# A change to a kernel

A Trainium2 kernel in raw Bass. Each change is traced through the code before it is run; then its result is given, and at the end why.

## The inputs

The reference program's inputs, by name, type and shape:

~~~text
x: float32 [625, 1024]
src: int32 [20625]
dst: int32 [20625]
edge_type_8: int32 [20625]
L0_gnn_weight: float32 [8, 1024, 1024]
L0_gnn_root: float32 [1024, 1024]
L0_gnn_bias: float32 [1024]
L0_gnn_w_gate: float32 [2048, 1024]
L0_gnn_b_gate: float32 [1024]
L0_ffn_weight_int8: int8 [1024, 1024]
L0_ffn_weight_scale: float32 [1024, 1]
L0_ffn_bias: float32 [1024]
L1_gnn_W: float32 [1024, 1024]
L1_gnn_b: float32 [1024]
L1_ffn_router_w: float32 [1024, 8]
L1_ffn_w1: float32 [8, 1024, 256]
L1_ffn_b1: float32 [8, 256]
L1_ffn_w2: float32 [8, 256, 1024]
L1_ffn_b2: float32 [8, 1024]
L1_ffn_sw1: float32 [1024, 256]
L1_ffn_sb1: float32 [256]
L1_ffn_sw2: float32 [256, 1024]
L1_ffn_sb2: float32 [1024]
~~~

## The kernel

This version passes the check below. Parts that the changes do not touch are left out, as marked.

~~~python
from contextlib import ExitStack
import numpy as np
import concourse.bass as bass
from concourse import mybir
F32 = mybir.dt.float32
F32R = mybir.dt.float32r
BF16 = mybir.dt.bfloat16
I32 = mybir.dt.int32
I8 = mybir.dt.int8
ALU = mybir.AluOpType
ACT = mybir.ActivationFunctionType
AX = mybir.AxisListType.X
N, D, R, E = 625, 1024, 8, 20625
P, C = 125, 5
NPAD = 626
# ... lines 16 to 22 left out
ACCN = 128 * 25008
EARLIER = 1024.0
# ... lines 25 to 34 stand in the diff
NB = 8
WINDOWS = (0, 4)
HALF = (slice(0, 512), slice(512, D))
# ... lines 38 to 40 left out
    def up(self, *events):
        self.n += self.step
        for ev in events:
            self.value_of[ev] = (self.sem, self.n)
        return self.sem, self.step
# ... lines 46 to 48 left out
    def wait_ge(self, sem, value):
        if self.had.get(id(sem), 0) < value:
            self.had[id(sem)] = value
            self.e.wait_ge(sem, value)
# ... lines 53 to 61 left out
class Banks:
# ... lines 63 to 65 left out
        self.turn, self.held, self.freed, self.of = 0, {}, [()] * NB, {}
    def take(self, name, *freed):
        while self.turn % NB in self.held.values():
            self.turn += 1
        b = self.turn % NB
        self.turn += 1
        self.held[name] = self.of[name] = b
        old = self.freed[b]
        self.freed[b] = freed or old
        return b, old
    def drop(self, *names):
        for name in names:
            del self.held[name]
def gnn_ffn_kernel(nc, x, src, dst, typ, w_root, w_rel, w_gate, w_gnn, w_e1, w_e2, w_s1, w_s2, w_int8,
                   rbias, gbias, wscale, fbias, nbias, router, b1, b2, out):
    hd = nc.dram_tensor("h_scratch", (R, 2, 128, C * 1024), F32, kind="Internal").ap()
    xed = nc.dram_tensor("xe_scratch", (NSP, D), F32, kind="Internal").ap()
# ... lines 83 to 88 left out
    with ExitStack() as ctx:
        def sb(name, shape, dt, where=ctx):
            return where.enter_context(nc.sbuf_tensor(name, shape, dt))
        phx = ExitStack()
        ZX = sb("ZX", [P, C, D], F32, phx)
        XLw = sb("XL", [128, C, D], F32, phx)
        phx.close()
# ... lines 96 to 102 stand in the diff
        xTh = sb("xTh", [128, 8, NPAD], F32R)
        xTl = sb("xTl", [128, 8, NPAD], F32R)
        sb("holex", [128, 2 * C * D - 16 * NPAD], F32)
        Uw = sb("U", [128, C, D], F32)
# ... lines 107 to 109 left out
        EOs = sb("EOs", [HC, 3, D], F32, phx)
# ... lines 111 to 114 left out
        BAw = sb("BA", [128, D], F32)
        BBw = sb("BB", [128, D], F32)
        U, XL, BA, BB = Uw[0:P], XLw[0:P], BAw[0:P], BBw[0:P]
        ident = sb("ident", [128, 128], F32)
        identb = sb("identb", [128, 128], BF16)
        onesf = sb("onesf", [128, 128], F32)
# ... lines 121 to 130 left out
        triu = sb("triu", [128, 128], F32)
        wt8 = sb("wt8", [P, 8], F32)
        dms = sb("dms", [P, 2 * C], F32)
        dms7 = sb("dms7", [P, 1], F32)
# ... lines 135 to 139 left out
        ps = ctx.enter_context(nc.psum_tensor("ps", [128, NB, 512], F32))
# ... lines 141 to 160 left out
        Z = sb("Z", [128, ACCN // 2048], F32, ph0)
# ... lines 162 to 172 left out
        X = sb("X", [P, C, D], F32, ph3)
# ... lines 174 to 184 left out
        gh = sb("gh", [P, C, D], F32R, ph5)
        gl = sb("gl", [P, C, D], F32R, ph5)
        ph5.close()
        ph6 = ExitStack()
        S7 = sb("S7", [HC, 2, N], F32R, ph6)
        ph6.close()
# ... lines 191 to 211 stand in the diff
        value_of, counts, known = {}, [], []
        def count(name, step=1):
            counts.append(Count(ctx.enter_context(nc.semaphore(name)), value_of, step))
            return counts[-1]
        def at(*event):
            return value_of[event] if known else value_of.get(event, (None, 0))
        product = count("products_done")
        a_hi, v_lo, p_lo = count("act_high_parts"), count("dve_low_parts"), count("pool_low_parts")
        a_row, v_row, p_row = count("act_done"), count("dve_done"), count("pool_done")
        a_out, v_out = count("act_evicted"), count("dve_evicted")
# ... lines 222 to 227 left out
        d_zero, d_slot = count("adj_zeroed", 16), count("slots_zeroed", 16)
        d_kr = [count(f"key_rows{i}", 16) for i in range(4)]
        d_acc = count("adj_added", 16)
        d_he = [count(f"h_out{i}", 16) for i in range(NHE)]
        d_adj = [count(f"adj_in{i}", 16) for i in range(2)]
        d_h = [count(f"h_in{i}", 16) for i in range(RT)]
# ... lines 234 to 239 stand in the diff
        d_g = [count(f"expert_back{i}", 16) for i in range(2 * C)]
        d_out = count("out_stored", 16)
        banks = Banks()
# ... lines 243 to 252 left out
        for hf in range(2):
# ... lines 254 to 260 left out
        for hf in range(2):
# ... lines 262 to 268 left out
        for n in range(8):
            if n < 6:
                group(w_e1[n + 1], 128, *[("e1", n + 1, t) for t in range(4)])
            group(w_e2[n], 128, *[("e2", n, t // 2, t % 2) for t in range(4)])
            if n == 6:
# ... lines 274 to 280 stand in the diff
        def high_parts(e, on, to, split):
            for i in range(split[0], min(to, len(tiles))):
# ... lines 283 to 288 left out
                e.copy(h, s).then_inc(*a_hi.up(("hi", i)))
# ... lines 290 to 295 left out
                    e.tensor_tensor(l, s, h.bitcast(F32), ALU.subtract).then_inc(*own.up(("lo", i)))
            split[0] = max(split[0], min(to, len(tiles)))
        adj_zeros = [accd.rearrange("(p a b) o -> p a (b o)", p=128, a=16)[:, a, :] for a in range(16)]
        zeros = []
# ... lines 300 to 309 left out
        adjacency = lambda r: accd[0:DUMMY, :].rearrange("(c p f) o -> p c (f o)", c=C, p=128)[:, :, r * N:(r + 1) * N]
        acr = [a[:].rearrange("p (c i) -> p c i", c=C) for a in acb]
        keep = [sm[:, 7, :], sm[:, 4, :]]
        whole, rest = whole_[:, 0:C, 0:N], rest_[:, 0:C, 0:N]
# ... lines 314 to 320 stand in the diff
            for r0, r1 in ((0, 128),) if c < C - 1 else ((0, 112), (112, P)):
                e.dma_start(to[r0:r1, c, :], x[c * P + r0:c * P + r1, :]).then_inc(*landed.up(*([event] if r1 >= P else [])))
        h_last = [("h_out", R - 1, hf, c) for hf in range(2) for c in range(C)]
        def sync(e, on):
            def load(g):
                source, rows, n = groups[g]
                name = next(k for k, i in tile.items() if tiles[i][0] == g)
                if g >= 2:
                    for i in range(len(tiles)):
                        if tiles[i][0] == g - 2:
                            on.wait_ge(*at("hi", i))
                            on.wait_ge(*at("lo", i))
                if name[0] == "gate" and g <= tiles[tile["gate", 0, 4]][0]:
                    on.wait_ge(*at("zx copied", 1))
                if g in (tiles[tile["e1", 2, 0]][0], tiles[tile["e2", 0, 0, 0]][0]):
                    on.wait_ge(*at("slots_in", 0, 1))
                e.dma_start(stage[0:rows, g % 2, 0:n * 512], source).then_inc(*d_group[g % 2].up(("loaded", g)))
            first = lambda *name: tiles[tile[name]][0]
            for i, a in enumerate((src, dst, typ)):
                e.dma_start(er[i][:], a.rearrange("(p t) -> p t", p=TK)).then_inc(*d_edge.up(("edges",)))
            x_rows(e, Uw, 0, d_x[0], ("x", 0))
            load(0)
            x_rows(e, Uw, 2, d_x[2], ("x", 2))
            x_rows(e, Uw, 4, d_x[4], ("x", 4))
# ... lines 345 to 350 stand in the diff
                if r >= 2:
                    on.wait_ge(*at("adj", r - 2))
                    on.wait_ge(*at("total", max(r - 2, 1)))
                e.dma_start(acr[r % 2], adjacency(r)).then_inc(*d_adj[r % 2].up(("acb", r)))
            def h_in(r, hf):
                for k in range(C):
# ... lines 357 to 359 left out
                    e.dma_start(ring[:, i % RT, :, :].bitcast(F32).rearrange("p a n -> p (a n)"), h_part(r, hf, k)).then_inc(*d_h[i % RT].up(("lo", i)))
            for g in range(2, first("gate", 0, 0)):
                load(g)
                if 12 <= g < 12 + len(zeros):
                    on.wait_ge(*at("Z"))
                    e.dma_start(*zeros[g - 12]).then_inc(*d_slot.up(("slot zero",)))
# ... lines 366 to 389 left out
            e.dma_start(BAw[:], wscale.partition_broadcast(128)).then_inc(*d_ba.up(("wscale",)))
            e.dma_start(BBw[:], fbias.partition_broadcast(128)).then_inc(*d_bb.up(("fbias",)))
            load(first("gnn", 1, 0))
# ... lines 393 to 404 stand in the diff
                    for hf in range(2):
                        on.wait_ge(*at("eo", n, j, hf))
                    e.dma_start(eod[row:row + HC, :], EOs[:, s, :]).then_inc(*d_eo[s].up(("eo out", n, j)))
                for g in range(first("s1", 0) + 9 + 2 * n, first("s1", 0) + 11 + 2 * n):
                    if g < len(groups):
                        load(g)
            for c in range(C):
                for hf in range(2):
                    on.wait_ge(*at("y own", c, hf))
                    for rows in (slice(0, 112), slice(112, P)):
                        e.dma_start(out_v[rows, c, HALF[hf]], X[rows, c, HALF[hf]]).then_inc(*d_out.up(("out",)))
            on.wait_ge(*at("out"))
        def tensor(e, on):
# ... lines 418 to 478 left out
            for unit in range(R + 2):
                for hf in range(2):
                    freed = lambda c, unit=unit, hf=hf: ("u" if unit == 0 else "he", unit, c, hf) if unit else ("u", 0, c, hf)
                    first = unit_tile(unit, hf, 0)
# ... lines 483 to 508 left out
            for r in range(R):
                def also(k):
                    if k == 2:
                        counts(r)
                    if r == R - 1:
                        most_turned(k)
# ... lines 515 to 556 left out
            for c in range(C):
# ... lines 558 to 572 left out
                pair = [banks.take(("adj turn", c, v), ("at", c)) for v in range(2)]
# ... lines 574 to 585 left out
            by_chunk(("gnn", 1), tile["gnn", 1, 0], 8, x_stat, lambda c: ("g", c, 1), lambda c: (), nothing, nothing)
# ... lines 587 to 592 left out
            for c in range(C):
                for hf in range(2):
# ... lines 595 to 603 left out
                    ins.then_inc(*product.up(("sum", c, hf), ("gnn end",)))
# ... lines 605 to 607 left out
            def logits(v):
                v0, vn = HV[v]
                b, freed = banks.take(("logits", v), ("logits", v, "out"))
                on.wait_ge(*at("n4", "lo", (2, 4)[v], 1))
                on.wait_ge(*at("router low"))
                for ev in freed:
                    on.wait_ge(*at(*ev))
                for k in range(8):
                    for n, (s, m) in enumerate(((rwh, xTh), (rwl, xTh), (rwh, xTl))):
# ... lines 617 to 623 stand in the diff
                    for (f, v), (b, old) in took.items():
                        v0, vn = HV[v] if n == 8 else (0, CAP)
                        on.wait_ge(*at("lo", i0 + t4))
                        for ev in (*ready, *old):
                            on.wait_ge(*at(*ev))
                        for kk in range(2):
                            k = 2 * t4 + kk
                            ws = slice(kk * 256 + f * 128, kk * 256 + (f + 1) * 128)
                            for j, (a, m) in enumerate(((mh, th), (mh, tl), (ml, th))):
# ... lines 633 to 638 stand in the diff
                    q, _ = xe_row(n, j)
                    for k4 in range(2):
                        b, freed = banks.take(("slots", n, j, k4), ("xel", n, j, k4))
# ... lines 642 to 647 left out
                        ins.then_inc(*product.up(("slots turned", n, j, k4)))
# ... lines 649 to 651 left out
            def routed_out(n):
                freed = (lambda j, hf: ("own low", j, hf)) if n == 7 else (lambda j, hf: ("eo", n, j, hf))
                took = {(j, hf): banks.take(("out", n, j, hf), freed(j, hf)) for hf in range(2) for j in range(2)}
                for hf in range(2):
                    for k in range(2):
                        i = tile["e2", n, hf, k]
                        mh, ml = rh[:, i % RT, :], rl[:, i % RT, :]
                        for j in range(2):
                            b, old = took[j, hf]
                            on.wait_ge(*at("lo", i))
                            on.wait_ge(*at("hl", n, 1, 0))
                            for ev in old:
                                on.wait_ge(*at(*ev))
                            h, l = (v[:, n % 2, k, j * HC:(j + 1) * HC] for v in (hh, hl))
                            for q, (a, m) in enumerate(((h, mh), (h, ml), (l, mh))):
                                ins = e.matmul(ps[0:HC, b, :], a, m, start=k == 0 and q == 0, stop=k == 1 and q == 2)
                            ins.then_inc(*product.up(("out", n, j, hf, k), *([("used", i)] if j == 1 else [])))
                banks.drop(*[("out", n, j, hf) for j, hf in took])
            def second_biases(hf, chunks):
# ... lines 671 to 677 stand in the diff
                    banks.drop(("b2", c, hf))
            logits(0)
            turn("n4", C - 2, U, ("n4", "norm", C - 2))
            turn("n4", C - 1, U, ("n4", "norm", C - 1))
            logits(1)
            b, freed = banks.take(("logits turn",), ("logits copied",))
# ... lines 684 to 686 left out
                on.wait_ge(*at(*ev))
            for c in range(C):
# ... lines 689 to 714 stand in the diff
            second_biases(0, range(C))
            expert_turn(0)
            expert_turn(1)
            routed_in(0)
            for n in range(6):
                routed_in(n + 1)
                expert_turn(n + 2)
                if n == 4:
# ... lines 723 to 727 left out
                    for j in range(2):
                        for c in range(C):
                            o = ps[0:HC, trio[j][0], c * P:(c + 1) * P] if c < 4 else ps[0:HC, trio[2][0], j * P:(j + 1) * P]
                            ins = e.transpose(o, BB[:, c * CAP + j * HC:c * CAP + (j + 1) * HC], ident[0:P, 0:P])
# ... lines 732 to 742 stand in the diff
                for j in range(2):
                    on.wait_ge(*at("own low", j, hf))
                for ev in freed:
                    on.wait_ge(*at(*ev))
                for j in range(2):
                    i = own_tile(j, hf)
# ... lines 749 to 763 stand in the diff
            for r in range(R):
# ... lines 765 to 768 left out
                for o, n0, nn in ((b, 0, 314), (b_, 314, N - 314)):
# ... lines 770 to 807 left out
        def scalar(e, on):
            split = [0]
# ... lines 810 to 994 left out
            def routed_out(n):
                for t in range(4):
                    highs(tile["e2", n, t // 2, t % 2] + RT)
                if n == 7:
                    for hf in range(2):
                        for j in range(2):
                            i = own_tile(j, hf)
                            on.wait_ge(*at("out", 7, j, hf, 1))
                            on.wait_ge(*at("used", i - RT))
                            e.copy(rh[0:HC, i % RT, :], ps[0:HC, banks.of["out", 7, j, hf], :]).then_inc(*a_out.up(("own high", j, hf)))
                    return
                for j in range(2):
                    m = 2 * n + j
# ... lines 1008 to 1013 stand in the diff
            logits(0)
# ... lines 1015 to 1028 stand in the diff
            for n in range(6):
                routed_in(n + 1)
                slots(n + 2)
                if n == 4:
# ... lines 1033 to 1035 left out
                    for j in range(2):
                        e.copy(S7[:, j, 0:4 * P], ps[0:HC, banks.of["s7", j], 0:4 * P]).then_inc(*a_out.up(("S7", j)))
                    e.copy(S7[:, :, 4 * P:N], ps[0:HC, banks.of["s7", 2], 0:2 * P].rearrange("p (j n) -> p j n", j=2)).then_inc(*a_out.up(("S7", 2)))
                routed_out(n)
# ... lines 1040 to 1050 stand in the diff
            def stats(name, c, hf, source, *ready):
                for ev in ready:
                    on.wait_ge(*at(*ev))
                e.bn_stats(st[:, c, hf, :], source[:, c, HALF[hf]]).then_inc(*v_row.up((name, "stat", c, hf)))
# ... lines 1055 to 1333 left out
                e.tensor_tensor(U[:, c, HALF[hf]], ps[0:P, banks.of["gnn", hf, c], :], BA[:, HALF[hf]], ALU.add).then_inc(*v_out.up(("g", c, hf)))
# ... lines 1335 to 1347 left out
            for c in range(C):
                for hf in range(2):
                    on.wait_ge(*at("sum", c, hf))
                    on.wait_ge(*at("inverse root"))
                    e.scalar_tensor_tensor(out=X[:, c, HALF[hf]], in0=ps[0:P, banks.of["sum", c, hf], :], scalar=deg[:, 3, c:c + 1], in1=X[:, c, HALF[hf]],
                                           op0=ALU.mult, op1=ALU.add).then_inc(*v_out.up(("x3", c, hf)))
                    stats("n4", c, hf, X, ("x3", c, hf))
                    if hf == 1 and c > 1:
# ... lines 1356 to 1364 stand in the diff
            col = lambda i: gs[:, i, :].unsqueeze(2).broadcast_to([P, C, 8])
            wtb = wt8[:].unsqueeze(1).broadcast_to([P, C, 8])
            on.wait_ge(*at("logits copied"))
            e.tensor_reduce(gs[:, 0, :], ga[0][:], AX, ALU.max).then_inc(*v_row.up(("top",)))
            on.wait_ge(*at("top"))
            e.tensor_tensor(ga[1][:], ga[0][:], col(0), ALU.subtract).then_inc(*v_row.up(("centred",)))
            on.wait_ge(*at("exp"))
            e.tensor_reduce(gs[:, 1, :], ga[2][:], AX, ALU.add).then_inc(*v_row.up(("exp sum",)))
            on.wait_ge(*at("exp sum"))
            e.reciprocal(gs[:, 2, :], gs[:, 1, :]).then_inc(*v_row.up(("exp inverse",)))
# ... lines 1375 to 1390 left out
            e.tensor_tensor(ga[5][:], ga[3][:], MK[:, 0, :, :], ALU.mult).then_inc(*v_row.up(("gate 1",)))
            on.wait_ge(*at("gate 1"))
            e.tensor_tensor(ga[5][:], ga[3][:], ga[5][:], ALU.subtract).then_inc(*v_row.up(("gates left",)))
            first_max(1, ga[5][:], MK[:, 1, :, :], ("gates left",), ("masks",))
            def middle(n, v, hs, *over):
                v0, vn = HV[v] if n == 8 else (0, CAP)
                for f in range(2):
                    o, h, l = (t[:, f, v0:v0 + vn] for t in hs)
                    on.wait_ge(*at("hm", n, f, v))
                    for ev in over:
                        on.wait_ge(*at(*ev))
                    e.tensor_copy(h, o).then_inc(*v_row.up(("hh", n, f, v)))
# ... lines 1403 to 1409 stand in the diff
            e.tensor_copy(tot[:].rearrange("p a c n -> p (a c n)"), ps[0:P, b, 80:160]).then_inc(*v_out.up(("ranks copied",)))
            e.memset(off[:, :, 0, :], 0.0).then_inc(*v_row.up(("off", 0)))
            on.wait_ge(*at("ranks copied"))
# ... lines 1413 to 1418 left out
            e.scalar_tensor_tensor(out=ga[6][:], in0=pos[:, 0, :, :], scalar=float(CAP), in1=MK[:, 0, :, :], op0=ALU.is_lt, op1=ALU.mult).then_inc(
                *v_row.up(("kept 1",)))
            e.tensor_scalar(tot[:, 0, 0, :], off[:, 0, C, :], float(CAP), None, ALU.min).then_inc(*v_row.up(("taken",)))
# ... lines 1422 to 1424 left out
            e.scalar_tensor_tensor(out=ga[7][:], in0=pos[:, 1, :, :], scalar=float(CAP), in1=MK[:, 1, :, :], op0=ALU.is_lt, op1=ALU.mult).then_inc(
                *v_row.up(("kept 2",)))
            on.wait_ge(*at("kept 2"))
            on.wait_ge(*at("ws8"))
            e.tensor_tensor(sv[:].rearrange("p k c n -> p (k c) n"), pos[:].rearrange("p k c n -> p (k c) n"), ws8[:], ALU.add).then_inc(*v_row.up(("sv",)))
            on.wait_ge(*at("sv"))
            e.tensor_tensor(sv[:, 0], sv[:, 0], ga[6][:], ALU.mult).then_inc(*v_row.up())
            e.tensor_tensor(sv[:, 1], sv[:, 1], ga[7][:], ALU.mult).then_inc(*v_row.up(("sv kept",)))
            on.wait_ge(*at("sv kept"))
# ... lines 1434 to 1446 stand in the diff
            middle(8, 1, (hsm, hsh, hsl))
            e.tensor_tensor(ga[0][:], ga[3][:], ga[6][:], ALU.mult).then_inc(*v_row.up())
            e.tensor_tensor(ga[1][:], ga[3][:], ga[7][:], ALU.mult).then_inc(*v_row.up(("g kept",)))
            on.wait_ge(*at("g kept"))
            e.tensor_reduce(gs[:, 5, :], ga[0][:], AX, ALU.add).then_inc(*v_row.up())
            e.tensor_reduce(gs[:, 6, :], ga[1][:], AX, ALU.add).then_inc(*v_row.up(("g12",)))
            on.wait_ge(*at("g12"))
            e.tensor_tensor(gs[:, 7, :], gs[:, 5, :], gs[:, 6, :], ALU.add).then_inc(*v_row.up(("denominator",)))
            on.wait_ge(*at("denominator"))
            e.tensor_scalar(gs[:, 7, :], gs[:, 7, :], float(np.finfo(np.float32).eps), None, ALU.max).then_inc(*v_row.up(("denominator 2",)))
            on.wait_ge(*at("denominator 2"))
            e.reciprocal(gs[:, 8, :], gs[:, 7, :]).then_inc(*v_row.up(("denominator 3",)))
            on.wait_ge(*at("denominator 3"))
            e.tensor_tensor(gs[:, 5, :], gs[:, 5, :], gs[:, 8, :], ALU.mult).then_inc(*v_row.up())
            e.tensor_tensor(gs[:, 6, :], gs[:, 6, :], gs[:, 8, :], ALU.mult).then_inc(*v_row.up(("g12 scaled",)))
            on.wait_ge(*at("g12 scaled"))
# ... lines 1463 to 1470 stand in the diff
                for cc in range(C):
                    on.wait_ge(*at("x plus fbias", cc))
                e.tensor_scalar(BB[:, c * CAP:(c + 1) * CAP], BA[:, 0:CAP], p7[:, c:c + 1], None, ALU.is_equal).then_inc(*v_row.up(("T7",)))
            for hf in range(2):
                for c in range(C):
                    on.wait_ge(*at("shared", hf, c))
                    on.wait_ge(*at("x3", c, hf))
                    on.wait_ge(*at("n4", "norm", c))
                    e.scalar_tensor_tensor(out=X[:, c, HALF[hf]], in0=ps[0:P, banks.of["shared", hf, c], :], scalar=0.1, in1=X[:, c, HALF[hf]],
                                           op0=ALU.mult, op1=ALU.add).then_inc(*v_out.up(("y shared", c, hf)))
            def second_biases(hf, chunks):
                for c in chunks:
                    on.wait_ge(*at("b2", c, hf))
                    on.wait_ge(*at("y shared", c, hf))
                    e.tensor_tensor(X[:, c, HALF[hf]], X[:, c, HALF[hf]], ps[0:P, banks.of["b2", c, hf], :], ALU.add).then_inc(*v_out.up(("y b2", c, hf)))
            def slots(n):
                for j in range(2):
                    for k4 in range(2):
                        ks, cols = slice(4 * k4, 4 * k4 + 4), slice(j * HC, (j + 1) * HC)
                        on.wait_ge(*at("xeh", n, j, k4))
                        e.tensor_tensor(xel[:, n % 2, ks, cols], ps[:, banks.of["slots", n, j, k4], 0:4 * HC].rearrange("p (k n) -> p k n", k=4),
                                        xeh[:, n % 2, ks, cols].bitcast(F32), ALU.subtract).then_inc(*v_out.up(("xel", n, j, k4)))
# ... lines 1493 to 1496 left out
            def routed_out(n):
                for t in range(4):
                    lows(tile["e2", n, t // 2, t % 2] + RT)
            def combine(c, k):
                on.wait_ge(*at("back", 2 * c + k))
                on.wait_ge(*at("comb"))
                for hf in range(2):
# ... lines 1504 to 1510 stand in the diff
            slots(1)
            routed_in(0)
            for n in range(6):
# ... lines 1514 to 1540 stand in the diff
                on.wait_ge(*at(*ev))
            for r in range(R):
# ... lines 1543 to 1549 left out
                e.tensor_scalar(crow[:, 314:N], ps[0:1, banks.of["many", 6], 0:N - 314], 1.0, None, ALU.max).then_inc(*f_dve.up(("f crow", r)))
# ... lines 1551 to 1583 left out
        def pool(e, on):
            split = [0]
            lows = lambda to: low_parts(e, on, to, split, p_lo)
            loose = dict(allow_small_or_imprecise_dtypes=True)
            e.memset(onesf[:], 1.0).then_inc(*p_row.up(("ones",)))
            on.wait_ge(*at("ones"))
            e.affine_select(out=ident[:], in_=onesf[:], pattern=[[-1, 128]], compare_op=ALU.is_equal, fill=0.0, base=0,
                            channel_multiplier=1).then_inc(*p_row.up(("ident",)))
            e.memset(Z[:], 0.0).then_inc(*p_row.up(("Z",)))
            e.memset(later[:], 1.0).then_inc(*p_row.up(("later ones",)))
            on.wait_ge(*at("later ones"))
            e.affine_select(out=later[:], in_=later[:], pattern=[[1, (2 * TG - 1) * 128]], compare_op=ALU.is_ge, fill=EARLIER, base=(1 - TG) * 128,
                            channel_multiplier=-1).then_inc(*p_row.up(("later",)))
            e.iota(dum[:], pattern=[[128, TG]], base=DUMMY, channel_multiplier=1, **loose).then_inc(*p_row.up(("dum",)))
            e.affine_select(out=triu[:], in_=onesf[:], pattern=[[1, 128]], compare_op=ALU.is_gt, fill=0.0, base=0,
# ... lines 1599 to 1605 stand in the diff
                on.wait_ge(*at("Z"))
                e.dma_start(place, Z[:]).then_inc(*d_zero.up(("adj zero",)))
# ... lines 1608 to 1615 left out
            for c in range(C):
                on.wait_ge(*at("total", R - 1))
                e.tensor_tensor(part_of(Atot, c, c), part_of(Atot, c, c), ident[0:P, 0:P], ALU.add).then_inc(*p_row.up(("self loops",)))
# ... lines 1619 to 1632 left out
            for c in range(C):
                on.wait_ge(*at("n2", "norm", c))
                on.wait_ge(*at("fbias"))
                e.tensor_tensor(X[:, c, :], X[:, c, :], BB[:], ALU.add).then_inc(*p_row.up(("x plus fbias", c)))
            on.wait_ge(*at("w8"))
            on.wait_ge(*at("gate", 1, C - 1))
            e.tensor_copy(Wb[:, 0, :], W8a[:, 0, :].bitcast(I8)).then_inc(*p_row.up(("wb", 0)))
            split[0] = G0 + 2
            for c in range(C):
                if c < C - 1:
                    for hf in range(2):
                        on.wait_ge(*at("ffn scaled", c, hf))
                        on.wait_ge(*at("x plus fbias", c))
                        e.tensor_tensor(X[:, c, HALF[hf]], X[:, c, HALF[hf]], U[:, c, HALF[hf]], ALU.add).then_inc(*p_row.up(("x2", c, hf)))
                lows(G0 + 2 + 2 * min(c + 1, 4))
# ... lines 1648 to 1658 stand in the diff
                for k in range(2):
# ... lines 1660 to 1666 stand in the diff
                    on.wait_ge(*at("filled"))
                    if n >= 2:
                        on.wait_ge(*at("slots turned", n - 2, j, 1))
                    e.dma_start(U[0:HC, q, :], xed[row:row + HC, :]).then_inc(*d_xe[q].up(("slots_in", n, j)))
            for n in range(8):
                slots_in(n)
            for i, g in enumerate(gathered):
                c, k = divmod(i, 2)
                for n, j in ((5, 1), (6, 0), (6, 1)):
                    on.wait_ge(*at("eo out", n, j))
# ... lines 1677 to 1686 stand in the diff
            for r in range(R):
                if r:
# ... lines 1689 to 1691 left out
                for hf in range(2):
                    for way in (5, 6):
                        for k in range(C):
# ... lines 1695 to 1699 left out
                            e.dma_start(Hf[:], h[:, 0:512]).then_inc(*d_fh.up(("f h high", r, hf, way, k)))
# ... lines 1701 to 1742 left out
def _layout(i):
    i = {k: np.asarray(v) for k, v in i.items()}
# ... lines 1745 to 1747 left out
    def up(w):
        return w.reshape(-1, 8, 128, 256).transpose(0, 2, 1, 3).reshape(-1, 128, 2048)
# ... lines 1750 to 1756 stand in the diff
        "w_rel": np.concatenate([square(w) for w in i["L0_gnn_weight"]]),
        "w_gate": square(i["L0_gnn_w_gate"]),
# ... lines 1759 to 1761 left out
        "w_int8": i["L0_ffn_weight_int8"].T.reshape(8, 128, D).transpose(1, 0, 2).reshape(128, 8 * D),
# ... lines 1763 to 1778 left out
~~~

## The check

Each version is built for the chip and then run in the instruction-level simulator with its race detector on. The run must end, and the outputs must be finite and agree with the reference within bounds. A version can fail by a data race, a semaphore race, a deadlock, NaN or inf, wrong values, a read of memory that it has not written, or a refusal by the build. The simulator fills memory that was never written with NaN and refuses most reads of bytes that still belong to an earlier tile.

## Change 1, to the kernel above

~~~diff
--- before.py
+++ after.py
@@ -25,10 +25,11 @@
 CAP = 196
 HC = CAP // 2
 NS = 8 * CAP
-NSP = NS + 2 * N
+NSP = NS + 2 * C * 128
 NS7 = 7 * CAP
 EPS = 1e-5
 MAGIC = 12582912.0
+K2 = 73
 RT = 10
 SW = 2048
 NHE = 6
@@ -96,7 +97,7 @@
         xeh = sb("xeh", [128, 2, 8, CAP], F32R, phx)
         xel = sb("xel", [128, 2, 8, CAP], F32R, phx)
         phx.close()
-        G = sb("G", [P, 2 * C, D], F32, phx)
+        G = sb("G", [128, 2 * C, D], F32, phx)
         phx.close()
         whole_, rest_ = (sb(n, [P, 8, NPAD], F32, phx) for n in ("whole", "rest"))
         phx.close()
@@ -191,21 +192,22 @@
         ph6 = ExitStack()
         hsm, hsh, hsl = (sb(n, [128, 2, NPAD], t, ph6) for n, t in (("hsm", F32), ("hsh", F32R), ("hsl", F32R)))
         hm, hh, hl = (sb(n, [128, 2, 2, CAP], t, ph6) for n, t in (("hm", F32), ("hh", F32R), ("hl", F32R)))
-        SI = sb("SI", [P, 2, C], I32, ph6)
-        SI7 = sb("SI7", [P, 2, C], I32, ph6)
+        SI = sb("SI", [128, 2, C], I32, ph6)
+        SI7 = sb("SI7", [128, 2, C], I32, ph6)
         ws8 = sb("ws8", [P, 2 * C, 8], F32, ph6)
         p7 = sb("p7", [P, 2 * C], F32, ph6)
         sv = sb("sv", [P, 2, C, 8], F32, ph6)
         sif = sb("sif", [P, 2 * C], F32, ph6)
-        b2s = sb("b2s", [9, D], F32, ph6)
-        cT = sb("cT", [9, N], F32, ph6)
+        b2s = sb("b2s", [K2, D], F32R, ph6)
+        cT = sb("cT", [K2, N], F32R, ph6)
         ga = [sb(f"ga{i}", [P, C, 8], F32, ph6) for i in range(8)]
         gs = sb("gs", [P, 10, C], F32, ph6)
         MK = sb("MK", [P, 2, C, 8], F32, ph6)
         tot = sb("tot", [P, 2, C, 8], F32, ph6)
         off = sb("off", [P, 2, C + 1, 8], F32, ph6)
         pos = sb("pos", [P, 2, C, 8], F32, ph6)
-        comb = sb("comb", [P, C, 9], F32, ph6)
+        comb = sb("comb", [P, C, K2], F32, ph6)
+        combh = sb("combh", [P, C, 9], F32R, ph6)
         ph6.close()
         lgT = BA[0:8, 0:N]
         cn = st[:].rearrange("p c a b -> p (c a b)")[:, 0:R * C].rearrange("p (r c) -> p r c", r=R)
@@ -234,6 +236,7 @@
         d_xl = count("x_again", 16)
         d_fa, d_fh, d_gr = (count(f"{n}", 16) for n in ("many_adj", "many_h", "rest_in"))
         d_sm, d_b2, d_w8 = count("router_in", 16), count("b2_in", 16), count("int8_in", 16)
+        d_lane = count("lanes_padded", 16)
         d_sc = count("slots_filled", 16)
         d_xe = [count(f"slots_in{i}", 16) for i in range(4)]
         d_eo = [count(f"expert_out{i}", 16) for i in range(3)]
@@ -274,7 +277,7 @@
                 group(w_e1[7], 128, *[("e1", 7, t) for t in range(4)])
         unit_tile = lambda unit, hf, k: tile[("root", hf, k) if unit == 0 else ("rel", unit - 1, hf, k) if unit <= R else ("zx", hf, k)]
         G0, S1 = tile["gnn", 0, 0], tile["s1", 0]
-        pool_lo = [*range(G0 + 2, G0 + 10), *range(S1 + 2, S1 + 8)]
+        pool_lo = [*range(G0 + 2, G0 + 10)]
         def places(i):
             g, t, rows = tiles[i]
             return stage[0:rows, g % 2, t * 512:(t + 1) * 512], rh[0:rows, i % RT, :], rl[0:rows, i % RT, :]
@@ -314,7 +317,8 @@
         part_of = lambda t, i, j: t[:, i, j * P:(j + 1) * P]
         pairs = [(i, j) for i in range(C) for j in range(i)]
         swaps = lambda c: [(i, j) for a, b in pairs[2 * c:2 * c + 2] for i, j in ((a, b), (b, a))] + [(c, c)]
-        gathered = [U[:, i, :] for i in range(C)] + [G[:, i, :] for i in range(7, 10)] + [BA[:], BB[:]]
+        gathered = [Uw[:, i, :] for i in range(C)] + [G[:, i, :] for i in range(7, 10)] + [BAw[:], BBw[:]]
+        own_order = [(0, 0), (1, 0), (0, 1), (1, 1), (2, 0), (2, 1), (3, 0), (3, 1), (4, 0), (4, 1)]
         xe_row = lambda n, j: (2 * (n % 2) + j, n * CAP + j * HC)
         own_tile = lambda j, hf: len(tiles) + 2 * j + hf
         def x_rows(e, to, c, landed, event):
@@ -345,6 +349,8 @@
             load(1)
             e.dma_start(BAw[:], rbias.partition_broadcast(128)).then_inc(*d_ba.up(("rbias",)))
             e.dma_start(BBw[:], gbias.partition_broadcast(128)).then_inc(*d_bb.up(("gbias",)))
+            on.wait_ge(*at("Z"))
+            e.dma_start(Uw[P:128, C - 1, :], Z[0:128 - P, 0:D]).then_inc(*d_lane.up(("lanes of none",)))
             def adjacency_in(r):
                 on.wait_ge(*at("added", TILES - 1))
                 on.wait_ge(*at("slot zero"))
@@ -393,12 +399,11 @@
             load(first("gnn", 1, 4))
             on.wait_ge(*at("ffn scaled", C - 1, 1))
             e.dma_start(BAw[:], nbias.partition_broadcast(128)).then_inc(*d_ba.up(("nbias",)))
-            for g in range(first("s1", 0), first("s1", 0) + 4):
+            for g in range(first("s1", 0), first("s1", 0) + 9):
                 load(g)
-            on.wait_ge(*at("gnn end"))
-            e.dma_start(b2s[:], b2).then_inc(*d_b2.up(("b2",)))
-            for g in range(first("s1", 0) + 4, first("s1", 0) + 9):
-                load(g)
+                if g == first("s1", 0) + 1:
+                    on.wait_ge(*at("gnn end"))
+                    e.dma_start(EOs[0:K2, 0, :], b2).then_inc(*d_b2.up(("b2",)))
             for n in range(7):
                 for j in range(2):
                     s, (_, row) = (2 * n + j) % 3, xe_row(n, j)
@@ -617,7 +622,7 @@
                         ins = e.matmul(ps[0:8, b, 0:vn], s[:, k, :], m[:, k, v0:v0 + vn], start=k == 0 and n == 0, stop=k == 7 and n == 2)
                 ins.then_inc(*product.up(("logits", v)))
                 banks.drop(("logits", v))
-            def expert_in(n, halves, i0, th, tl, ready, freed, closes):
+            def expert_in(n, halves, i0, th, tl, ready, freed, closes, also=None):
                 took = {(f, v): banks.take(("in", n, f, v), freed(f, v)) for f in range(2) for v in halves}
                 for t4 in range(4):
                     mh, ml = rh[:, (i0 + t4) % RT, :], rl[:, (i0 + t4) % RT, :]
@@ -633,6 +638,8 @@
                                 ins = e.matmul(ps[:, b, 0:vn], a[:, ws], m[:, k, v0:v0 + vn], start=k == 0 and j == 0, stop=k == 7 and j == 2)
                         done = [("used", i0 + t4)] if closes and f == 1 else []
                         ins.then_inc(*product.up(("in", n, f, v, t4), *done))
+                    if also:
+                        also(t4)
                 banks.drop(*[("in", n, f, v) for f, v in took])
             def expert_turn(n):
                 for j in range(2):
@@ -671,7 +678,8 @@
                 for c in chunks:
                     b, freed = banks.take(("b2", c, hf), ("y b2", c, hf))
                     on.wait_ge(*at("cT"))
-                    on.wait_ge(*at("b2"))
+                    on.wait_ge(*at("b2 high"))
+                    on.wait_ge(*at("b2 low"))
                     for ev in freed:
                         on.wait_ge(*at(*ev))
                     e.matmul(ps[0:P, b, :], cT[:, c * P:(c + 1) * P], b2s[:, HALF[hf]], start=True, stop=True).then_inc(*product.up(("b2", c, hf)))
@@ -689,26 +697,29 @@
                 ins = e.transpose(ps[0:P, b, 8 * c:8 * c + 8], lgT[:, c * P:(c + 1) * P], ident[0:8, 0:8])
             ins.then_inc(*product.up(("logits turned",)))
             banks.drop(("logits turn",))
-            b, freed = banks.take(("rank",), ("ranks copied",))
-            shared = lambda v, closes: expert_in(8, (v,), S1, xTh, xTl, (("n4", "lo", C - 1, 1), ("pad again",)), lambda f, v: ("hm", 8, f, v), closes)
+            def ranks(t4):
+                if t4 == 2:
+                    b, freed = banks.take(("rank",), ("ranks copied",))
+                    m = MK[:].rearrange("p a c n -> p (a c n)")
+                    on.wait_ge(*at("masks"))
+                    on.wait_ge(*at("triu"))
+                    for ev in freed:
+                        on.wait_ge(*at(*ev))
+                    e.matmul(ps[0:P, b, 0:80], triu[0:P, 0:P], m, start=True, stop=True)
+                    e.matmul(ps[0:P, b, 80:160], onesf[0:P, 0:P], m, start=True, stop=True).then_inc(*product.up(("ranks",)))
+                    banks.drop(("rank",))
+            shared = lambda v, closes: expert_in(8, (v,), S1, xTh, xTl, (("n4", "lo", C - 1, 1), ("pad again",)), lambda f, v: ("hm", 8, f, v), closes,
+                                                 None if v else ranks)
             shared(0, False)
-            m = MK[:].rearrange("p a c n -> p (a c n)")
-            on.wait_ge(*at("masks"))
-            on.wait_ge(*at("triu"))
-            for ev in freed:
-                on.wait_ge(*at(*ev))
-            e.matmul(ps[0:P, b, 0:80], triu[0:P, 0:P], m, start=True, stop=True)
-            e.matmul(ps[0:P, b, 80:160], onesf[0:P, 0:P], m, start=True, stop=True).then_inc(*product.up(("ranks",)))
-            banks.drop(("rank",))
             shared(1, True)
             for hf in range(2):
                 by_tile(("shared", hf), tile["s2", hf, 0], 2, hs_stat, lambda c: ("y shared", c, hf), (("hl", 8, 1, 0), ("hl", 8, 1, 1)))
             pair = [banks.take(("comb", v), ("cT half", v)) for v in range(2)]
-            on.wait_ge(*at("comb"))
+            on.wait_ge(*at("comb low"))
             for ev in (*pair[0][1], *pair[1][1]):
                 on.wait_ge(*at(*ev))
             for c in range(C):
-                o = ps[0:9, pair[0][0], c * P:(c + 1) * P] if c < 4 else ps[0:9, pair[1][0], 0:P]
+                o = ps[0:K2, pair[0][0], c * P:(c + 1) * P] if c < 4 else ps[0:K2, pair[1][0], 0:P]
                 ins = e.transpose(o, comb[:, c, :], ident[0:P, 0:P])
             ins.then_inc(*product.up(("comb turned",)))
             banks.drop(("comb", 0), ("comb", 1))
@@ -732,11 +743,11 @@
                     ins.then_inc(*product.up(("T7 turned",)))
                     banks.drop(*[("s7", v) for v in range(3)])
                 routed_out(n)
+                if n < C:
+                    second_biases(1, (n,))
             routed_out(6)
             routed_in(7)
-            second_biases(1, range(3))
             routed_out(7)
-            second_biases(1, range(3, C))
             def own(c, hf):
                 b, freed = banks.take(("own", c, hf), ("y own", c, hf))
                 on.wait_ge(*at("S7", 2))
@@ -749,15 +760,9 @@
                     for v in (rh, rl):
                         ins = e.matmul(ps[0:P, b, :], S7[:, j, c * P:(c + 1) * P], v[0:HC, i % RT, :], start=j == 0 and v is rh, stop=j == 1 and v is rl)
                 ins.then_inc(*product.up(("own", c, hf)))
-            own(0, 0)
-            own(1, 0)
-            own(0, 1)
-            for c in range(C):
-                if c:
-                    own(c, 1)
-                    if c + 1 < C:
-                        own(c + 1, 0)
-                banks.drop(("own", c, 0), ("own", c, 1))
+            for c, hf in own_order:
+                own(c, hf)
+                banks.drop(("own", c, hf))
         def many_products(e, on, freed):
             for ev in [*many_starts, *freed]:
                 on.wait_ge(*at(*ev))
@@ -1008,6 +1013,7 @@
                     for hf in range(2):
                         on.wait_ge(*at("out", n, j, hf, 1))
                         on.wait_ge(*at("gnn end"))
+                        on.wait_ge(*at("b2 low"))
                         if m >= 3:
                             on.wait_ge(*at("eo out", (m - 3) // 2, (m - 3) % 2))
                         e.copy(EOs[:, m % 3, HALF[hf]], ps[0:HC, banks.of["out", n, j, hf], :]).then_inc(*a_out.up(("eo", n, j, hf)))
@@ -1015,14 +1021,16 @@
             turned("n4", C - 2, xTh)
             turned("n4", C - 1, xTh)
             logits(1)
+            on.wait_ge(*at("b2"))
+            e.copy(b2s[:], EOs[0:K2, 0, :]).then_inc(*a_row.up(("b2 high",)))
             on.wait_ge(*at("centred"))
             e.activation(ga[2][:], ga[1][:], ACT.Exp).then_inc(*a_row.up(("exp",)))
             highs(S1 + RT)
             silu(8, 0, hsm, ("gnn end",))
             silu(8, 1, hsm, ("gnn end",))
             on.wait_ge(*at("comb turned"))
-            e.copy(cT[:, 0:4 * P], ps[0:9, banks.of["comb", 0], 0:4 * P]).then_inc(*a_out.up(("cT half", 0)))
-            e.copy(cT[:, 4 * P:N], ps[0:9, banks.of["comb", 1], 0:P]).then_inc(*a_out.up(("cT half", 1), ("cT",)))
+            e.copy(cT[:, 0:4 * P], ps[0:K2, banks.of["comb", 0], 0:4 * P]).then_inc(*a_out.up(("cT half", 0)))
+            e.copy(cT[:, 4 * P:N], ps[0:K2, banks.of["comb", 1], 0:P]).then_inc(*a_out.up(("cT half", 1), ("cT",)))
             slots(0)
             slots(1)
             routed_in(0)
@@ -1040,11 +1048,6 @@
             routed_out(6)
             routed_in(7)
             routed_out(7)
-            for c in range(1, C):
-                g = gathered[2 * c + 1]
-                on.wait_ge(*at("back", 2 * c + 1))
-                on.wait_ge(*at("comb"))
-                e.activation(g, g, ACT.Copy, scale=gs[:, 6, c:c + 1]).then_inc(*a_row.up(("back scaled", c)))
         def vector(e, on):
             split = [0]
             lows = lambda to: low_parts(e, on, to, split, v_lo)
@@ -1356,9 +1359,12 @@
                         turned("n4", c - 2, xTh, xTl)
                 begin("n4", c)
                 finish("n4", c, X, c < C - 1, ("g low", c, 0), ("g low", c, 1))
-            lows(S1 + 8)
+            lows(S1 + 4)
             turned("n4", C - 2, xTh, xTl)
             turned("n4", C - 1, xTh, xTl)
+            lows(S1 + 6)
+            on.wait_ge(*at("b2 high"))
+            e.tensor_tensor(b2s[32:41, :], EOs[32:41, 0, :], b2s[32:41, :].bitcast(F32), ALU.subtract).then_inc(*v_row.up(("b2 low",)))
             on.wait_ge(*at("logits turned"))
             on.wait_ge(*at("gnn end"))
             e.tensor_copy(ga[0][:], ps[0:P, banks.of["logits turn",], 0:40].rearrange("p (c n) -> p c n", c=C)).then_inc(*v_out.up(("logits copied",)))
@@ -1403,7 +1409,6 @@
                     on.wait_ge(*at("hh", n, f, v))
                     e.tensor_tensor(l, o, h.bitcast(F32), ALU.subtract).then_inc(*v_row.up(("hl", n, f, v)))
             lows(S1 + RT)
-            middle(8, 0, (hsm, hsh, hsl), ("gnn end",))
             on.wait_ge(*at("ranks"))
             b = banks.of["rank",]
             e.tensor_copy(pos[:].rearrange("p a c n -> p (a c n)"), ps[0:P, b, 0:80]).then_inc(*v_out.up(("pos copied",)))
@@ -1434,13 +1439,15 @@
             e.tensor_reduce(sif[:], sv[:].rearrange("p k c n -> p (k c) n"), AX, ALU.add).then_inc(*v_row.up(("slot",)))
             on.wait_ge(*at("slot"))
             on.wait_ge(*at("dms"))
-            e.tensor_tensor(SI[:].rearrange("p k c -> p (k c)"), sif[:], dms[:], ALU.add).then_inc(*v_row.up(("SI",)))
+            on.wait_ge(*at("lanes"))
+            e.tensor_tensor(SI[0:P].rearrange("p k c -> p (k c)"), sif[:], dms[:], ALU.add).then_inc(*v_row.up(("SI",)))
+            middle(8, 0, (hsm, hsh, hsl), ("gnn end",))
             on.wait_ge(*at("SI"))
             e.tensor_reduce(sif[:], sv[:, :, :, 0:7].rearrange("p k c n -> p (k c) n"), AX, ALU.add).then_inc(*v_row.up(("slot 7",)))
             on.wait_ge(*at("slot 7"))
             e.tensor_tensor(sif[:], sif[:], dms[:], ALU.add).then_inc(*v_row.up(("slot 7 or none",)))
             on.wait_ge(*at("slot 7 or none"))
-            e.tensor_scalar(SI7[:].rearrange("p k c -> p (k c)"), sif[:], dms7[:, 0:1], None, ALU.min).then_inc(*v_row.up(("SI7",)))
+            e.tensor_scalar(SI7[0:P].rearrange("p k c -> p (k c)"), sif[:], dms7[:, 0:1], None, ALU.min).then_inc(*v_row.up(("SI7",)))
             e.tensor_tensor(p7[:].unsqueeze(2), sv[:].rearrange("p k c n -> p (k c) n")[:, :, 7:8], dms[:].unsqueeze(2), ALU.add).then_inc(*v_row.up(("p7s",)))
             on.wait_ge(*at("p7s"))
             e.tensor_tensor(p7[:, 0:C], p7[:, 0:C], p7[:, C:2 * C], ALU.min).then_inc(*v_row.up(("p7",)))
@@ -1463,8 +1470,14 @@
             e.tensor_tensor(ga[0][:], ga[6][:], col(5), ALU.mult).then_inc(*v_row.up())
             e.tensor_tensor(ga[1][:], ga[7][:], col(6), ALU.mult).then_inc(*v_row.up(("comb parts",)))
             on.wait_ge(*at("comb parts"))
+            on.wait_ge(*at("comb zeros"))
             e.tensor_tensor(comb[:, :, 0:8], ga[0][:], ga[1][:], ALU.add).then_inc(*v_row.up())
             e.memset(comb[:, :, 8:9], 0.1).then_inc(*v_row.up(("comb",)))
+            on.wait_ge(*at("comb"))
+            e.tensor_copy(combh[:], comb[:, :, 0:9]).then_inc(*v_row.up(("comb high",)))
+            e.tensor_copy(comb[:, :, 32:41], comb[:, :, 0:9]).then_inc(*v_row.up())
+            on.wait_ge(*at("comb high"))
+            e.tensor_tensor(comb[:, :, 64:K2], comb[:, :, 0:9], combh[:].bitcast(F32), ALU.subtract).then_inc(*v_row.up(("comb low",)))
             for c in range(C):
                 on.wait_ge(*at("p7"))
                 on.wait_ge(*at("slot numbers"))
@@ -1504,7 +1517,7 @@
                     on.wait_ge(*at("y b2", c, hf))
                 if k:
                     on.wait_ge(*at("y back", c, 0))
-                e.scalar_tensor_tensor(out=X[:, c, :], in0=gathered[2 * c + k], scalar=gs[:, 5 + k, c:c + 1], in1=X[:, c, :],
+                e.scalar_tensor_tensor(out=X[:, c, :], in0=gathered[2 * c + k][0:P], scalar=gs[:, 5 + k, c:c + 1], in1=X[:, c, :],
                                        op0=ALU.mult, op1=ALU.add).then_inc(*v_row.up(("y back", c, k)))
             second_biases(0, range(C))
             slots(0)
@@ -1514,27 +1527,29 @@
                 routed_in(n + 1)
                 slots(n + 2)
                 routed_out(n)
+                if n < C:
+                    second_biases(1, (n,))
             routed_out(6)
             routed_in(7)
-            second_biases(1, range(3))
+            routed_out(7)
             combine(0, 0)
-            combine(0, 1)
-            routed_out(7)
             for hf in range(2):
+                combine(hf, 1 - hf)
                 for j in range(2):
                     i = own_tile(j, hf)
                     on.wait_ge(*at("own high", j, hf))
                     e.tensor_tensor(rl[0:HC, i % RT, :], ps[0:HC, banks.of["out", 7, j, hf], :], rh[0:HC, i % RT, :].bitcast(F32), ALU.subtract).then_inc(
                         *v_out.up(("own low", j, hf)))
-            second_biases(1, range(3, C))
-            for c in range(C):
-                if c + 1 < C:
-                    combine(c + 1, 0)
-                for hf in range(2):
-                    on.wait_ge(*at("own", c, hf))
-                    on.wait_ge(*at("y back", c, 1))
-                    on.wait_ge(*at("comb"))
-                    e.scalar_tensor_tensor(out=X[:, c, HALF[hf]], in0=ps[0:P, banks.of["own", c, hf], :], scalar=comb[:, c, 7:8], in1=X[:, c, HALF[hf]],
+            for c, hf in own_order:
+                if (c, hf) == (1, 0):
+                    combine(1, 1)
+                elif c > 1 and hf == 0:
+                    combine(c, 0)
+                    combine(c, 1)
+                on.wait_ge(*at("own", c, hf))
+                on.wait_ge(*at("y back", c, 1))
+                on.wait_ge(*at("comb"))
+                e.scalar_tensor_tensor(out=X[:, c, HALF[hf]], in0=ps[0:P, banks.of["own", c, hf], :], scalar=comb[:, c, 7:8], in1=X[:, c, HALF[hf]],
                                            op0=ALU.mult, op1=ALU.add).then_inc(*v_out.up(("y own", c, hf)))
         def many_vector(e, on):
             for ev in many_starts:
@@ -1599,7 +1614,7 @@
                             channel_multiplier=-1).then_inc(*p_row.up(("triu",)))
             e.iota(wt8[:], pattern=[[-1, 8]], base=8, channel_multiplier=0, **loose).then_inc(*p_row.up(("wt8",)))
             e.iota(dms7[:], pattern=[[0, 1]], base=NS7, channel_multiplier=1, **loose).then_inc(*p_row.up())
-            e.iota(dms[:], pattern=[[P, 2 * C]], base=NS, channel_multiplier=1, **loose).then_inc(*p_row.up(("dms",)))
+            e.iota(dms[:], pattern=[[128, 2 * C]], base=NS, channel_multiplier=1, **loose).then_inc(*p_row.up(("dms",)))
             for c in range(C):
                 on.wait_ge(*at("x", c))
             for place in adj_zeros:
@@ -1648,11 +1663,11 @@
             on.wait_ge(*at("flag"))
             with e.If(e.value_load(many[0:1, 0:1])):
                 rest_pool(e, Waiter(e))
-            split[0] = S1 + 2
-            for c in range(2, C):
-                lows(S1 + 2 + 2 * (c - 1))
             on.wait_ge(*at("gnn end"))
-            e.iota(ws8[:], pattern=[[-P, 2 * C], [CAP, 8]], base=-NS, channel_multiplier=-1, **loose).then_inc(*p_row.up(("ws8",)))
+            e.memset(comb[:], 0.0).then_inc(*p_row.up(("comb zeros",)))
+            e.iota(SI[:].rearrange("p k c -> p (k c)"), pattern=[[128, 2 * C]], base=NS, channel_multiplier=1).then_inc(*p_row.up())
+            e.iota(SI7[:].rearrange("p k c -> p (k c)"), pattern=[[0, 2 * C]], base=NS7, channel_multiplier=1).then_inc(*p_row.up(("lanes",)))
+            e.iota(ws8[:], pattern=[[-128, 2 * C], [CAP, 8]], base=-NS, channel_multiplier=-1, **loose).then_inc(*p_row.up(("ws8",)))
             on.wait_ge(*at("logits turned"))
             e.iota(BA[:, 0:CAP], pattern=[[1, CAP]], base=NS7, channel_multiplier=0, **loose).then_inc(*p_row.up(("slot numbers",)))
             for c in range(C):
@@ -1660,7 +1675,8 @@
                     on.wait_ge(*at("SI"))
                     on.wait_ge(*at("n4", "norm", c))
                     on.wait_ge(*at("slot zero"))
-                    e.indirect_dma_start(xed, bass.IndirectOffsetOnAxis(ap=SI[:, k, c:c + 1], axis=0), U[:, c, :], None).then_inc(*d_sc.up(("filled",)))
+                    on.wait_ge(*at("lanes of none"))
+                    e.indirect_dma_start(xed, bass.IndirectOffsetOnAxis(ap=SI[:, k, c:c + 1], axis=0), Uw[:, c, :], None).then_inc(*d_sc.up(("filled",)))
             def slots_in(n):
                 for j in range(2):
                     q, row = xe_row(n, j)
@@ -1677,10 +1693,6 @@
                 for ev in (("slots turned", 6, 1, 1), ("slots turned", 7, 1, 1), ("in", 8, 1, 1, 3), ("T7 turned",), ("SI7",), ("slot zero",)):
                     on.wait_ge(*at(*ev))
                 e.indirect_dma_start(g, None, eod, bass.IndirectOffsetOnAxis(ap=SI7[:, k, c:c + 1], axis=0)).then_inc(*d_g[i].up(("back", i)))
-            for c in range(1, C):
-                on.wait_ge(*at("back scaled", c))
-                on.wait_ge(*at("y back", c, 0))
-                e.tensor_tensor(X[:, c, :], X[:, c, :], gathered[2 * c + 1], ALU.add).then_inc(*p_row.up(("y back", c, 1)))
         def many_pool(e, on):
             for ev in many_starts:
                 on.wait_ge(*at(*ev))
@@ -1750,7 +1762,9 @@
     def down(w):
         return w.reshape(-1, 2, 128, 2, 512).transpose(0, 2, 3, 1, 4).reshape(-1, 128, 2048)
     b1 = np.concatenate([i["L1_ffn_b1"], i["L1_ffn_sb1"][None]]).reshape(9, 2, 128).transpose(2, 0, 1).reshape(128, 18)
-    b2 = np.concatenate([i["L1_ffn_b2"], i["L1_ffn_sb2"][None]])
+    b2 = np.zeros((K2, D), np.float32)
+    for row in (0, 32, 64):
+        b2[row:row + 9] = np.concatenate([i["L1_ffn_b2"], i["L1_ffn_sb2"][None]])
     a = {
         "x": i["x"], "src": i["src"], "dst": i["dst"], "typ": i["edge_type_8"],
         "w_root": square(i["L0_gnn_root"]),
~~~

### Trace

1. Hunks in order.
- Constants: `NSP` becomes 1568+1280=2848; `K2`=73.
- `G`, `SI` and `SI7` get 128 partitions. `b2s` and `cT` become [73,·] F32R. `comb` becomes [P,5,73] and `combh` is new.
- New semaphore `lanes_padded`. `pool_lo` loses S1+2..S1+7. `gathered` uses 128 lanes. `own_order` is new.
- Sync: a new DMA `Z` -> `Uw[P:128, C-1]`; b2 goes to `EOs` slot 0 after load s1+1.
- Tensor: ranks move inside shared(0) at t4=2; there is a 73-row comb turn; second biases are interleaved; own banks are dropped at once.
- Scalar: a `b2 high` copy, and the `back scaled` work is removed.
- Vector: lows are split, `b2 low` is added, `middle(8,0)` moves, comb is split in parts, combine is reordered.
- Pool: iotas over 128 lanes, memset of comb, a wait on the new lanes; its final adds go.
- Host: b2 is laid out at rows 0, 32 and 64.

2. Is the 73-row product right? `b2s[:]` is the rounded copy of all rows, then rows 32..40 become EOs minus the rounded value. `comb` columns 0..8 and 32..40 hold the value, rounded when `cT` is copied to F32R; columns 64..72 hold value minus `combh`. The sum is high·high + high·low + low·high. Rows 9..31 and 41..63 are zero on both sides (`e.memset(comb[:], 0.0)`, `np.zeros`). Vector waits on `comb zeros` before writing. The operands of the subtraction at partition 32 start in one quadrant. It closes on values.

3. Are the parts ordered? The b2 DMA waits on `gnn end`; scalar waits `b2`; vector waits `b2 high`; tensor waits `b2 high` and `b2 low`. The first `eo` write into EOs waits on `b2 low`, which itself follows `b2 high`. The turn waits on `comb low`, and the untagged copy to 32:41 is an earlier increment of the same v_row count, so it is covered. PSUM output is ps[0:73], 500 columns in one bank and 125 in another.

4. Indices. `dms` is 1568+128i+p and `ws8` is -1568-128i-p+196n, so a kept entry gives pos+196n and a dropped one 1568+128i+p. The greatest is 1568+1152+127=2847, inside 2848. Scatter rows stay unique within each DMA. Lanes 125..127 of `SI` come from the pool iota; vector waits on `lanes` before writing `SI[0:P]`. `SI7` reaches 1372+127=1499. The shape of `eod` and the zeroed rows are left out; with 1568 rows this fits.

5. Source lanes of the scatter. Chunks 0..3 each take 128 rows of x, from row c * P on, into `Uw`, so lanes 125..127 are finite there. Chunk 4 stops at 125, hence the new DMA. Its read is `Z[0:3, 0:1024]`; Z has 128·25008/2048=1563 columns, so it fits. The scatter waits on `lanes of none`, which closes write-to-read on Uw.

6. Does anything hold Z until that DMA has read it? Z lives in `ph0`, a stack whose bytes are given to later phases. The earlier readers of Z are the adjacency zeros (`adj zero`) and the slot zeros (`slot zero`). `adjacency_in` waits `on.wait_ge(*at("added", TILES - 1))` and `on.wait_ge(*at("slot zero"))` before it writes `acr[r % 2]`. It reads accd, not the slot rows, so the second wait protects bytes of Z from being replaced. The new reader counts on a separate semaphore, `d_lane`. The name `lanes of none` is new, so unseen unchanged lines cannot wait on it, and the only printed wait is in pool's scatter, far later, after `SI` and the n4 norms.

7. Could the queue order it? Both are sync-issued. The lane DMA has 3 rows and needs few engines, while the slot zeros run on others or more. The Trainium skill's DMA page says completion is not FIFO per issuing engine and that an ordering needs the full semaphore of the DMA itself. Full `slot zero` counts therefore say nothing about `d_lane`. The first write over Z[0:3], by the adjacency input or another later phase, is unordered with this read. The exact address of `acb` is left out; the meaning of the `slot zero` wait is the evidence for the overlap.

8. Ring work moved from pool. Vector now does lows of S1+2..S1+5 before `logits copied`, and scalar must have made high parts up to S1+5 before it waits on `centred`. Those scalar lines are left out; the old pool pacing of two tiles per chunk suggests they came there. Sync holds group s1+2 until `gnn end`; tiles below S1+8 sit in groups s1 and s1+1, so no cycle appears in the printed part.

9. Ranks. `took` holds two banks, rank takes another at t4=2, and its matmuls wait on `masks`, made before vector's `lows(S1+RT)`. Tile S1+3 for t4=3 is already low by `lows(S1+6)`. `middle(8,0)` after `SI` needs `hm` from shared(0), which does not wait on it.

10. The tail. Vector runs combine(0,0), (0,1), low parts hf 0, combine(1,0), low parts hf 1, then `own_order` with (1,1) before own (1,0). Every y own has its y back earlier on vector. Own number 9 meets a bank used by own number 1 and waits on its `y own`, in the same order as vector. The gathers wait on turns, `eo out` 6 and `SI7`, none of which needs low parts of expert 7. The removed pool adds took no wait that others need.

11. G slices 7..9 lie at bytes 28672..40960, past xeh/xel (25088), over xTl, guarded by `("in", 8, 1, 1, 3)`. ph6 grows about 1.5 KB; the total cannot be formed.

12. Weighing: the arithmetic and most waits close. The open places are the scalar highs and the `eod` rows, both resting on unseen lines. The strongest fault is the read of Z by the lane DMA, on a semaphore that no later writer of Z's bytes awaits. It is an ordering fault on every schedule if Z is overlaid, and would be reported as a data race before any value goes wrong. The forecast is a data race, with doubt about the unseen layout.

Verdict before the run: it fails with a data race (chance of passing: 42 in 100).

### Result

The version passed the check. It also gave the right result on a Trainium2 chip.

## Why change 1 passed

A near version deadlocked:

~~~text
DeadlockException: Deadlock detected!
simulate(): machine quiescent with 64 timeline(s) still parked — deadlock:
  core 0 I-10821: parked on SemWait { wait: SyncWait { sync_type: semaphore, id: 154, ant_name: Some("b2_in"), wait_mode: sem_ge_imm, wait_value: Some(16), wait_reg: None }, receive_overhead_ns: 8 }
  core 0 I-13375: parked on SemWait { wait: SyncWait { sync_type: semaphore, id: 104, ant_name: Some("act_done"), wait_mode: sem_ge_imm, wait_value: Some(92), wait_reg: None }, receive_overhead_ns: 7 }
[cut]
~~~

From that version to this one:

~~~diff
--- before.py
+++ after.py
@@ -400,10 +400,9 @@
             on.wait_ge(*at("ffn scaled", C - 1, 1))
             e.dma_start(BAw[:], nbias.partition_broadcast(128)).then_inc(*d_ba.up(("nbias",)))
-            for g in range(first("s1", 0), first("s1", 0) + 4):
+            for g in range(first("s1", 0), first("s1", 0) + 9):
                 load(g)
-            on.wait_ge(*at("gnn end"))
-            e.dma_start(EOs[0:K2, 0, :], b2).then_inc(*d_b2.up(("b2",)))
-            for g in range(first("s1", 0) + 4, first("s1", 0) + 9):
-                load(g)
+                if g == first("s1", 0) + 1:
+                    on.wait_ge(*at("gnn end"))
+                    e.dma_start(EOs[0:K2, 0, :], b2).then_inc(*d_b2.up(("b2",)))
             for n in range(7):
                 for j in range(2):
~~~

The easiest place to break is the new round trip for `b2`. Sync issues its DMA, scalar waits for it and makes `b2 high`, and vector waits `on.wait_ge(*at("b2 high"))` after only `lows(S1 + 6)`. The low parts of S1+6 and S1+7 come later on vector, at `lows(S1 + RT)`.

The code's rule is that `load(g)` first waits for `hi` and `lo` of every tile of group g-2. The near version issued four loads before the b2 DMA. The fourth, of group s1+3, needs the lows of group s1+1, likely S1+4 to S1+7. Vector cannot make the last two until `b2 high`, which needs the DMA behind that load.

The message fits. `b2_in` at 16 is likely scalar's `at("b2")`, and `act_done` at 92 is likely vector's `at("b2 high")`, since `a_row` is `act_done`. Sync's wait is in the cut part.

Here `if g == first("s1", 0) + 1:` puts the DMA after two loads, which need only tiles of groups s1-2 and s1-1. The loads that need S1 lows come after it.

The trace in hindsight. Steps 6 and 7 went wrong. The read `e.dma_start(Uw[P:128, C - 1, :], Z[0:128 - P, 0:D])` was taken to race because `adjacency_in` waits for `slot zero` and not for `d_lane`. That no printed wait follows `d_lane` early is true. That a later buffer covers those 4096 bytes of three partitions, unordered with the read, was inferred from another DMA's wait and shown by no printed address. The run reported no race. Step 7's claim that full `slot zero` counts say nothing about `d_lane` was also too strong: the Trainium skill's DMA page says that each engine's semaphore increment lands only after every earlier write from that engine, so later slot zeros that use the same engines would cover the earlier lane DMA, and their shapes are not printed. What separates or orders the bytes is not printed, so the suspicion should have stayed open instead of deciding the verdict.

Step 3 listed the b2 waits but not the `load` waits ahead of the DMA on sync. Step 8 came near: it placed group s1+2 behind `gnn end` and found no cycle, but never joined `lows(S1 + 6)`, the wait for `b2 high` and the g-2 rule. The printed code allowed most of that check (the lines that group the s1 and s2 tiles and scalar's earlier high parts are left out), and in this version no load ahead of the DMA waits for a tile from S1 on.

To carry over. When a new DMA shares an in-order queue with buffer loads, list the waits of every load ahead of it and check that none needs work its consumer engine does only after waiting for that DMA. For a DMA's read of SBUF and a later write, as here, a missing wait proves a race only once the bytes are shown to overlap and nothing else orders the two.
